# A change to a kernel

A Trainium2 kernel in raw Bass. Each change is traced through the code before it is run; then its result is given, and at the end why.

## The inputs

The reference program's inputs, by name, type and shape:

~~~text
x: float32 [4096, 512]
adj: int32 [4096, 4096]
L0_gnn_W: float32 [8, 512, 64]
L0_gnn_a1: float32 [8, 64]
L0_gnn_a2: float32 [8, 64]
L1_gnn_W: float32 [512, 512]
L1_gnn_a: float32 [1, 8, 128]
L2_gnn_W: float32 [512, 512]
L2_gnn_a_l: float32 [4, 128]
L2_gnn_a_r: float32 [4, 128]
L3_gnn_w_self: float32 [512, 512]
L3_gnn_w_neigh: float32 [512, 512]
~~~

## The kernel

This version passes the check below. Parts that the changes do not touch are left out, as marked.

~~~python
import concourse.bass as bass
from concourse import mybir
from contextlib import ExitStack
# ... lines 4 to 10 stand in the diff
AX = mybir.AxisListType
N = 4096
F = 512
P = 128
NC = N // P
KC = F // P
# ... lines 17 to 27 stand in the diff
    nc.all_engine_barrier()
def free_semaphores(nc, sems):
    nc.clear_and_free_semaphores(sems)
    nc.all_engine_barrier()
class Layer:
# ... lines 33 to 45 stand in the diff
        def sem(name):
            sems.append(nc.alloc_semaphore(name))
            return sems[-1]
# ... lines 49 to 58 stand in the diff
                for b in range(2):
                    sp.wait_ge(converted[b], ONE + t)
                    sp.dma_start(raw[b][:, :], adj[bass.ds((2 * t + b) * P, P), :]).then_inc(loaded[b], 16)
        @block.vector
        def _(dve):
            with dve.Fori(0, NC // 2) as t:
                for b in range(2):
                    dve.wait_ge(loaded[b], ONE + 16 * t + 16)
                    dve.wait_ge(bank_turned[b], ONE + 4 * t)
                    nc.vector.tensor_scalar(one[b][:, :], raw[b][:, :], 0.0, None, ALU.is_gt)\
# ... lines 69 to 96 stand in the diff
class Norm:
    def __init__(self, nc, sb, sem, G):
        self.nc, self.G = nc, G
# ... lines 100 to 110 left out
        self.ready = sem("x_ready")
    def rows(self, dve, g, x, b):
        nc, G, step, base = self.nc, self.G, self.step, ONE + self.STEPS * g
# ... lines 114 to 139 left out
    def rsqrt(self, act, g):
# ... lines 141 to 143 left out
        self.nc.scalar.activation(self.rs0[:, :], self.lnv[:, :], ACT.Exp, scale=-0.5).then_inc(self.rs0_ready, 1)
def add_elu(nc, dve, g, xg, og, neg, sems):
    dve.wait_ge(sems["added"], ONE + 2 * g)
    nc.vector.tensor_scalar(neg[:, :, :], og, 0.0, None, ALU.min).then_inc(sems["neg"], 1)
    nc.vector.scalar_tensor_tensor(xg, og, 0.0, xg, ALU.max, ALU.add).then_inc(sems["added"], 1)
    dve.wait_ge(sems["exp"], ONE + g + 1)
    dve.wait_ge(sems["added"], ONE + 2 * g + 1)
# ... lines 151 to 157 stand in the diff
    LOADS = 16 * (2 if ln else 1)
    ctx = ExitStack()
    with ctx:
        def sb(name, shape, dt):
            return ctx.enter_context(nc.sbuf_tensor(f"{name}_{number}", shape, dt))
        def ps(name, shape, dt):
            return ctx.enter_context(nc.psum_tensor(f"{name}_{number}", shape, dt))
        sems = []
        def sem(name):
            sems.append(nc.alloc_semaphore(f"{name}_{number}"))
            return sems[-1]
        w_sb = sb("w_sb", [P, KC, F], F32)
        wa_tmp = sb("wa_tmp", [P, KC, F], F32)
        a_bc = sb("a_bc", [P, 2, F], F32)
        wa = sb("wa", [P, KC, 2 * H], F32)
        x = sb("x", [P, 2, G, F], F32)
        if ln:
            o = sb("o", [P, 2, G, F], F32)
            neg = wa_tmp
            norm = Norm(nc, sb, sem, G)
            eluw = {k: sem(f"elu_{k}") for k in ("neg", "exp", "added")}
# ... lines 179 to 185 stand in the diff
        rho = sb("rho", [P, G, 2, H], F32)
        vf = [sb(f"vf{b}", [P, H, 2, D + 1], F32) for b in range(2)]
# ... lines 188 to 196 stand in the diff
        x_stored = [sem(f"x_stored{b}") for b in range(2)]
        turned = [sem(f"turned{b}") for b in range(2)]
        xT_ready = sem("xT_ready")
        f_done, f_copied = sem("f_done"), sem("f_copied")
        fT_done, fT_copied, fT_stored = sem("fT_done"), sem("fT_copied"), sem("fT_stored")
        wx_done, rho_step, v_ready = sem("wx_done"), sem("rho_step"), sem("v_ready")
        high_ready, low_ready = sem("high_ready"), sem("low_ready")
        v_stored = [sem(f"v_stored{b}") for b in range(2)]
        rf_step, rf_ready = sem("rf_step"), sem("rf_ready")
        start_at_one(nc, sems)
        block = ctx.enter_context(nc.Block())
# ... lines 208 to 210 left out
        f1_v = f1_dram[0:H, :].rearrange("h (g c p) -> g h c p", c=G, p=P)
        v_v = v_dram[:, 0:H * lay.VW].rearrange("(c p) m -> c p m", p=P)
# ... lines 213 to 230 left out
        def _(dve):
# ... lines 232 to 250 left out
            def values(g):
# ... lines 252 to 260 left out
                for c in range(G):
# ... lines 262 to 268 left out
                    nc.vector.tensor_copy(vf[b][:, :, :, D:D + 1],
# ... lines 270 to 278 stand in the diff
                    layernorm(2 * r + 1, r, 1)
# ... lines 280 to 285 left out
            else:
                with dve.Fori(0, NG) as g:
                    values(g)
# ... lines 289 to 294 stand in the diff
                if elu:
# ... lines 296 to 298 left out
            def turn(g, r, b):
                act.wait_ge(wx_done, ONE + G * g)
                for c in range(G):
                    act.wait_ge(turned[b], ONE + G * r + c + 1)
                    nc.scalar.activation(xT[:, c, :, :], pT[c % 2][:, :, :], ACT.Copy).then_inc(xT_ready, 1)
                act.wait_ge(f_done, ONE + g + 1)
                act.wait_ge(fT_done, ONE + g)
                nc.scalar.activation(fst[:, :, :], pF, ACT.Copy).then_inc(f_copied, 1)
                nc.scalar.activation(f12[:, bass.ds(G * g, G), 0:2 * H], pF, ACT.Copy).then_inc(f_copied, 1)
# ... lines 308 to 318 stand in the diff
                    act.dma_start(v_v[G * g + c], vh[c % 2][:, :, :, :, :].rearrange("p h k s d -> p (h k s d)"))\
                        .then_inc(v_stored[c % 2], 16)
                for c in range(G):
                    b = c % 2
                    act.wait_ge(v_stored[b], ONE + 16 * (2 * g + c // 2))
                    act.wait_ge(v_ready, ONE + 3 * (G * g + c) + 3)
                    nc.scalar.activation(vh[b][:, :, :, 0, :], vf[b][:, :, :, :], ACT.Copy).then_inc(high_ready, 1)
# ... lines 326 to 331 stand in the diff
            def rows(g, r, b):
# ... lines 333 to 335 left out
            rows(0, 0, 0)
# ... lines 337 to 350 left out
                    act.wait_ge(x_stored[b], ONE + 16 * (NG // 2))
# ... lines 352 to 358 stand in the diff
            with pool.Fori(0, NC // 2) as t:
                for b in range(2):
                    pool.wait_ge(high_ready, ONE + 2 * t + b + 1)
                    nc.gpsimd.tensor_tensor(vh[b][:, :, :, 1, :], vf[b][:, :, :, :], vh[b][:, :, :, 0, :], ALU.subtract)\
                        .then_inc(low_ready, 1)
        @block.tensor
        def _(pe):
            def group(g, r, b):
                for c in range(G):
# ... lines 368 to 375 left out
                    for kc in range(KC):
                        last = nc.tensor.transpose(pT[c % 2][:, kc, :], x[:, b, c, kc * P:(kc + 1) * P], ident[:, :])
                    last.then_inc(turned[b], 1)
                pe.wait_ge(f_copied, ONE + 4 * g)
                for c in range(G):
                    pe.wait_ge(xT_ready, ONE + G * g + c + 1)
# ... lines 382 to 414 stand in the diff
            return ctx.enter_context(nc.sbuf_tensor(f"{name}_{number}", shape, dt))
        sems = []
# ... lines 417 to 581 stand in the diff
    ctx = ExitStack()
    with ctx:
        def sb(name, shape, dt):
            return ctx.enter_context(nc.sbuf_tensor(f"{name}_{number}", shape, dt))
        r_bc = sb("r_bc", [P, F], F32)
# ... lines 587 to 593 stand in the diff
    with ctx:
        def sb(name, shape, dt):
            return ctx.enter_context(nc.sbuf_tensor(f"{name}_3a", shape, dt))
        def ps(name, shape, dt):
            return ctx.enter_context(nc.psum_tensor(f"{name}_3a", shape, dt))
        sems = []
        def sem(name):
            sems.append(nc.alloc_semaphore(f"{name}_3a"))
            return sems[-1]
# ... lines 603 to 609 left out
        xT = sb("xT", [P, 2, KC, P], F32)
# ... lines 611 to 614 left out
        pW = [ps(f"pW{b}", [P, F], F32) for b in range(2)]
# ... lines 616 to 620 left out
        turned = [sem(f"turned{b}") for b in range(2)]
# ... lines 622 to 624 left out
        block = ctx.enter_context(nc.Block())
# ... lines 626 to 630 left out
        def _(sp):
            for k, w in enumerate((w_self, w_neigh)):
                sp.dma_start(w_rows[:, k, :, :], w.rearrange("(c p) f -> p c f", p=P)).then_inc(w_loaded, 16)
            with sp.Fori(0, NG // 2) as r:
                for b in range(2):
                    sp.wait_ge(turned[b], ONE + G * r)
                    sp.wait_ge(x_stored[b], ONE + 16 * r)
                    sp.dma_start(x[:, b, :, :], x_v[2 * r + b]).then_inc(x_loaded[b], 16)
                    sp.dma_start(o[:, b, :, :], o_v[2 * r + b]).then_inc(x_loaded[b], 16)
# ... lines 640 to 691 left out
        def _(pe):
# ... lines 693 to 705 left out
            with pe.Fori(0, NG // 2) as r:
                for b in range(2):
                    g = 2 * r + b
                    for c in range(G):
# ... lines 710 to 716 left out
                        last.then_inc(turned[b], 1)
# ... lines 718 to 722 left out
                        for kc in range(KC):
                            last = nc.tensor.matmul(pW[c % 2][:, :], xT[:, c % 2, kc, :], wT[:, kc, :],
# ... lines 725 to 731 stand in the diff
            return ctx.enter_context(nc.sbuf_tensor(f"{name}_3b", shape, dt))
        sems = []
# ... lines 734 to 749 stand in the diff
            dve.wait_ge(split, ONE + 1)
            nc.vector.tensor_tensor(rest[:, 0, :], x0[:, :], parts[:, :, 0], ALU.subtract).then_inc(split, 1)
            dve.wait_ge(split, ONE + 2)
            nc.vector.tensor_copy(parts[:, :, 1], rest[:, 0, :]).then_inc(split, 1)
            dve.wait_ge(split, ONE + 3)
# ... lines 755 to 785 stand in the diff
    with ctx:
        def sb(name, shape, dt):
            return ctx.enter_context(nc.sbuf_tensor(f"{name}_3c", shape, dt))
        sems = []
        def sem(name):
            sems.append(nc.alloc_semaphore(f"{name}_3c"))
            return sems[-1]
# ... lines 793 to 796 left out
        stored = [sem(f"stored{b}") for b in range(2)]
        y_step, added = sem("y_step"), sem("added")
        start_at_one(nc, sems)
        block = ctx.enter_context(nc.Block())
        x_v = x_dram.rearrange("(g c p) f -> g p c f", c=G, p=P)
        y_v = y_dram.rearrange("(g c p) f -> g p c f", c=G, p=P)
        out_v = out.rearrange("(g c p) f -> g p c f", c=G, p=P)
        @block.sync
        def _(sp):
            with sp.Fori(0, NG // 2) as r:
                for b in range(2):
                    sp.wait_ge(stored[b], ONE + 16 * r)
                    sp.dma_start(x[:, b, :, :], x_v[2 * r + b]).then_inc(loaded[b], 16)
                    sp.dma_start(y[:, b, :, :], y_v[2 * r + b]).then_inc(loaded[b], 16)
        @block.scalar
        def _(act):
            with act.Fori(0, NG // 2) as r:
                for b in range(2):
                    g = 2 * r + b
                    norm.rsqrt(act, g)
                    act.wait_ge(norm.ready, ONE + G * g + G)
                    act.dma_start(out_v[g], x[:, b, :, :]).then_inc(stored[b], 16)
            for b in range(2):
                act.wait_ge(stored[b], ONE + 16 * (NG // 2))
        @block.vector
        def _(dve):
            with dve.Fori(0, NG // 2) as r:
                for b in range(2):
                    g = 2 * r + b
                    dve.wait_ge(loaded[b], ONE + 32 * r + 32)
                    for c in range(G):
                        nc.vector.scalar_tensor_tensor(y[:, b, c, :], r_bc[:, :], s_col[:, bass.ds(G * g + c, 1)],
                                                       y[:, b, c, :], ALU.mult, ALU.add).then_inc(y_step, 1)
# ... lines 830 to 833 left out
                    norm.rows(dve, g, x, b)
    free_semaphores(nc, sems)
def gat_kernel(nc, x, adj, W0, a1, a2, W1, a, W2, a_l, a_r, w_self, w_neigh, out):
    def dram(name, shape, dt):
        return nc.dram_tensor(name, shape, dt, kind="Internal").ap()
# ... lines 839 to 857 stand in the diff
            def _(pool):
                nc.gpsimd.memset(ident[:, :], 0.0).then_inc(made, 1)
                nc.gpsimd.memset(ident_bf[:, :], 0.0).then_inc(made, 1)
                pool.wait_ge(made, 2)
                for m in (ident, ident_bf):
                    nc.gpsimd.affine_select(out=m[:, :], in_=m[:, :], compare_op=ALU.not_equal, fill=1.0, base=0,
# ... lines 864 to 883 stand in the diff
    import numpy as np
# ... lines 885 to 897 left out
~~~

## The check

Each version is built for the chip and then run in the instruction-level simulator with its race detector on. The run must end, and the outputs must be finite and agree with the reference within bounds. A version can fail by a data race, a semaphore race, a deadlock, NaN or inf, wrong values, a read of memory that it has not written, or a refusal by the build. The simulator fills memory that was never written with NaN and refuses most reads of bytes that still belong to an earlier tile.

## Change 1, to the kernel above

~~~diff
--- before.py
+++ after.py
@@ -4,7 +4,6 @@
 F32 = mybir.dt.float32
 BF16 = mybir.dt.bfloat16
 F16 = mybir.dt.float16
-I8 = mybir.dt.int8
 I32 = mybir.dt.int32
 ALU = mybir.AluOpType
 ACT = mybir.ActivationFunctionType
@@ -17,11 +16,8 @@
 EPS = 1e-5
 SLOPE = 0.2
 VSCALE = 512.0
-IB = 1024
-NIB = N // IB
-CB = IB // P
-PASSES = 4
 ONE = 1
+TINY = 1e-30
 def start_at_one(nc, sems):
     for s in sems:
         nc.gpsimd.sem_inc(s, ONE)
@@ -33,13 +29,20 @@
     def __init__(self, heads):
         self.H = heads
         self.D = F // heads
-        self.HP = heads // PASSES
         self.VW = 2 * 2 * (self.D + 1)
-def load_adjacency(nc, adj, code, ident_bf):
+        self.CPB = 512 // (2 * (self.D + 1))
+        if self.CPB == 3:
+            self.CPB = 2
+        self.IB = 8 * self.CPB * P
+        self.NIB = N // self.IB
+        self.CB = self.IB // P
+def load_adjacency(nc, adj, mask, mask_dram, ident_bf):
     ctx = ExitStack()
     with ctx:
         raw = [ctx.enter_context(nc.sbuf_tensor(f"adj_raw{b}", [P, N], I32)) for b in range(2)]
         one = [ctx.enter_context(nc.sbuf_tensor(f"adj_one{b}", [P, N], BF16)) for b in range(2)]
+        G = 4
+        odd = [ctx.enter_context(nc.sbuf_tensor(f"adj_odd{b}", [P, NC // 2, G * P], BF16)) for b in range(2)]
         turned = [[ctx.enter_context(nc.psum_tensor(f"adj_turned{b}{g}", [P, 8, P], BF16)) for g in range(4)]
                   for b in range(2)]
         sems = []
@@ -49,10 +52,12 @@
         loaded = [sem(f"adj_loaded{b}") for b in range(2)]
         converted = [sem(f"adj_converted{b}") for b in range(2)]
         bank_turned = [sem(f"adj_bank_turned{b}") for b in range(2)]
-        coded_dve = [sem(f"adj_coded_dve{b}") for b in range(2)]
-        coded_act = [sem(f"adj_coded_act{b}") for b in range(2)]
+        kept = [sem(f"adj_kept{b}") for b in range(2)]
+        staged = [sem(f"adj_staged{b}") for b in range(2)]
+        stored = [sem(f"adj_stored{s}") for s in range(2)]
         start_at_one(nc, sems)
         block = ctx.enter_context(nc.Block())
+        dram_v = mask_dram.rearrange("c p (g i) -> g p c i", i=G * P)
         @block.sync
         def _(sp):
             with sp.Fori(0, NC // 2) as t:
@@ -69,28 +74,34 @@
                         .then_inc(converted[b], 1)
                     for g in range(2):
                         dve.wait_ge(bank_turned[b], ONE + 4 * t + g + 1)
-                        nc.vector.tensor_scalar(code[:, 8 * g:8 * g + 8, bass.ds((2 * t + b) * P, P)],
-                                                turned[b][g][:, :, :], 2.0, -1.0, ALU.mult, ALU.add)\
-                            .then_inc(coded_dve[b], 1)
+                        nc.vector.tensor_copy(mask[:, 8 * g:8 * g + 8, bass.ds((2 * t + b) * P, P)],
+                                              turned[b][g][:, :, :]).then_inc(kept[b], 1)
         @block.scalar
         def _(act):
-            with act.Fori(0, NC // 2) as t:
-                for b in range(2):
-                    for g in range(2, 4):
-                        act.wait_ge(bank_turned[b], ONE + 4 * t + g + 1)
-                        nc.scalar.activation(code[:, 8 * g:8 * g + 8, bass.ds((2 * t + b) * P, P)],
-                                             turned[b][g][:, :, :], ACT.Copy, bias=-1.0, scale=2.0)\
-                            .then_inc(coded_act[b], 1)
+            with act.Fori(0, NC // (2 * G)) as t:
+                for s in range(2):
+                    act.wait_ge(stored[s], ONE + 16 * t)
+                    for c in range(G):
+                        b = c % 2
+                        for g in range(2, 4):
+                            act.wait_ge(bank_turned[b], ONE + 4 * (4 * t + 2 * s + c // 2) + g + 1)
+                            nc.scalar.activation(odd[s][:, 8 * (g - 2):8 * (g - 2) + 8, c * P:(c + 1) * P],
+                                                 turned[b][g][:, :, :], ACT.Copy).then_inc(staged[b], 1)
+                    for b in range(2):
+                        act.wait_ge(staged[b], ONE + 2 * (4 * t + 2 * s + 2))
+                    act.dma_start(dram_v[2 * t + s], odd[s][:, :, :]).then_inc(stored[s], 16)
+            for s in range(2):
+                act.wait_ge(stored[s], ONE + 16 * (NC // (2 * G)))
         @block.tensor
         def _(pe):
             with pe.Fori(0, NC // 2) as t:
                 for b in range(2):
                     pe.wait_ge(converted[b], ONE + t + 1)
-                    pe.wait_ge(coded_dve[b], ONE + 2 * t)
-                    pe.wait_ge(coded_act[b], ONE + 2 * t)
+                    pe.wait_ge(kept[b], ONE + 2 * t)
+                    pe.wait_ge(staged[b], ONE + 2 * t)
                     for g in range(4):
                         for c in range(8):
-                            j = (8 * g + c) * P
+                            j = (2 * (8 * (g % 2) + c) + g // 2) * P
                             last = nc.tensor.transpose(turned[b][g][:, c, :], one[b][:, j:j + P], ident_bf[:, :])
                         last.then_inc(bank_turned[b], 1)
     free_semaphores(nc, sems)
@@ -151,7 +162,7 @@
     nc.vector.scalar_tensor_tensor(xg, neg[:, :, :], -1.0, xg, ALU.add, ALU.add).then_inc(sems["added"], 1)
 def prepare(nc, lay, number, x_in, attn, elu, w, a_src, a_dst, x_out, v_dram, f1_dram, cols, ident):
     H, D = lay.H, lay.D
-    f12, beta, rowf = cols
+    f12, beta, ndelta, rowf = cols
     G = 4
     NG = NC // G
     ln = attn is not None
@@ -179,7 +190,7 @@
             x_ready = norm.ready
         xT = sb("xT", [P, G, KC, P], F32)
         fst = sb("fst", [P, G, 2 * H], F32)
-        fT = sb("fT", [2 * H, G, P], F32)
+        fT = sb("fT", [2 * H, G, P], I32)
         ebd = sb("ebd", [P, G, 2, H], F32)
         ebr = sb("ebr", [P, G, 2, H], BF16)
         rec = sb("rec", [P, G, 2, H], F32)
@@ -188,9 +199,10 @@
         vh = [sb(f"vh{b}", [P, H, 2, 2, D + 1], F16) for b in range(2)]
         rfm = sb("rfm", [P, NC, H, 2], F32)
         pT = [ps(f"pT{b}", [P, KC, P], F32) for b in range(2)]
-        pW = [ps(f"pW{b}", [P, F], F32) for b in range(2)]
+        pW = [ps(f"pW{c}", [P, F], F32) for c in range(G)]
         pF = ps("pF", [P, G, P], F32)[:, :, 0:2 * H]
-        pFT = ps("pFT", [P, G, P], F32)[0:2 * H, :, :]
+        pFT_f = ps("pFT", [P, G, P], F32)[0:2 * H, :, :]
+        pFT = pFT_f.bitcast(I32)
         w_loaded, a_loaded = sem("w_loaded"), sem("a_loaded")
         wa_step, wa_ready = sem("wa_step"), sem("wa_ready")
         x_loaded = [sem(f"x_loaded{b}") for b in range(2)]
@@ -270,9 +282,12 @@
                                           rho[:, c, :, :].rearrange("p k (h o) -> p h k o", o=1)).then_inc(v_ready, 1)
                     dve.wait_ge(wx_done, ONE + G * g + c + 1)
                     for k in range(2):
-                        nc.vector.tensor_tensor(vf[b][:, :, k, 0:D], pW[b][:, :].rearrange("p (h o) -> p h o", h=H),
+                        nc.vector.tensor_tensor(vf[b][:, :, k, 0:D], pW[c][:, :].rearrange("p (h o) -> p h o", h=H),
                                                 rho[:, c, k, :].rearrange("p (h o) -> p h o", o=1).to_broadcast([P, H, D]), ALU.mult)\
                             .then_inc(v_ready, 1)
+                dve.wait_ge(fT_done, ONE + g + 1)
+                dve.wait_ge(fT_stored, ONE + 16 * g)
+                nc.vector.tensor_scalar(fT[:, :, :], pFT, -2, None, ALU.bitwise_and).then_inc(fT_copied, 1)
             if ln:
                 layernorm(0, 0, 0)
                 with dve.Fori(0, NG // 2 - 1) as r:
@@ -289,6 +304,11 @@
             f1 = f12[:, :, 0:H]
             for k, s in enumerate((1.0 - SLOPE, SLOPE - 1.0)):
                 nc.vector.tensor_scalar(rfm[:, :, :, k], f1, s, 0.0, ALU.mult, ALU.min).then_inc(rf_step, 1)
+            f2 = f12[:, :, H:2 * H]
+            nc.vector.tensor_scalar(f2, f2, TINY, None, ALU.add).then_inc(rf_step, 1)
+            nc.vector.tensor_scalar(ndelta[:, :, 0:H], beta[:, :, 1, 0:H], -1.0, None, ALU.mult).then_inc(rf_step, 1)
+            dve.wait_ge(rf_step, ONE + 4)
+            nc.vector.tensor_scalar(f2.bitcast(I32), f2.bitcast(I32), 1, None, ALU.bitwise_or).then_inc(rf_step, 1)
         @block.scalar
         def _(act):
             def rsqrt(g):
@@ -308,11 +328,6 @@
                 act.wait_ge(rho_step, ONE + 4 * g)
                 nc.scalar.activation(ebd[:, :, 0, :], pF[:, :, H:2 * H], ACT.Exp).then_inc(f_copied, 1)
                 nc.scalar.activation(ebd[:, :, 1, :], pF[:, :, H:2 * H], ACT.Exp, scale=SLOPE).then_inc(f_copied, 1)
-                act.wait_ge(fT_done, ONE + g + 1)
-                act.wait_ge(fT_stored, ONE + 16 * g)
-                nc.scalar.activation(fT[:, :, :], pFT, ACT.Copy).then_inc(fT_copied, 1)
-                act.wait_ge(fT_copied, ONE + g + 1)
-                act.dma_start(f1_v[g], fT[0:H, :, :]).then_inc(fT_stored, 16)
             def high(g):
                 def store(c):
                     act.wait_ge(low_ready, ONE + G * g + c + 1)
@@ -326,6 +341,8 @@
                     if c:
                         store(c - 1)
                 store(G - 1)
+                act.wait_ge(fT_copied, ONE + g + 1)
+                act.dma_start(f1_v[g], fT[0:H, :, :].bitcast(F32)).then_inc(fT_stored, 16)
             def store_rows(g, r, b):
                 act.wait_ge(x_ready, ONE + G * (g + 1))
                 act.dma_start(xo_v[g], x[:, b, :, :]).then_inc(x_stored[b], 16)
@@ -352,7 +369,7 @@
             act.wait_ge(fT_stored, ONE + 16 * NG)
             for b in range(2):
                 act.wait_ge(v_stored[b], ONE + 16 * (NC // 2))
-            act.wait_ge(rf_step, ONE + 2)
+            act.wait_ge(rf_step, ONE + 5)
             nc.scalar.activation(rowf[:, :, 0:2 * H], rfm[:, :, :, :].rearrange("p c h k -> p c (h k)"), ACT.Exp).then_inc(rf_ready, 1)
         @block.gpsimd
         def _(pool):
@@ -382,33 +399,31 @@
                     for kc in range(KC):
                         last = nc.tensor.matmul(pF[:, c, :], xT[:, c, kc, :], wa[:, kc, :], start=kc == 0, stop=kc == KC - 1)
                 last.then_inc(f_done, 1)
+                for c in range(G):
+                    if c == 0:
+                        pe.wait_ge(v_ready, ONE + 3 * G * g)
+                    for kc in range(KC):
+                        last = nc.tensor.matmul(pW[c][:, :], xT[:, c, kc, :], w_sb[:, kc, :],
+                                                start=kc == 0, stop=kc == KC - 1)
+                    last.then_inc(wx_done, 1)
                 pe.wait_ge(f_copied, ONE + 4 * g + 1)
                 pe.wait_ge(fT_copied, ONE + g)
                 for c in range(G):
-                    last = nc.tensor.transpose(pFT[:, c, :], fst[:, c, :], ident[:, :])
+                    last = nc.tensor.transpose(pFT_f[:, c, :], fst[:, c, :], ident[:, :])
                 last.then_inc(fT_done, 1)
-                for c in range(G):
-                    if c < 2:
-                        pe.wait_ge(v_ready, ONE + 3 * G * g)
-                    else:
-                        pe.wait_ge(v_ready, ONE + 3 * (G * g + c - 1))
-                    for kc in range(KC):
-                        last = nc.tensor.matmul(pW[c % 2][:, :], xT[:, c, kc, :], w_sb[:, kc, :],
-                                                start=kc == 0, stop=kc == KC - 1)
-                    last.then_inc(wx_done, 1)
             pe.wait_ge(wa_step, ONE + 4)
             with pe.Fori(0, NG // 2) as r:
                 for b in range(2):
                     group(2 * r + b, r, b)
     free_semaphores(nc, sems)
-def attend(nc, lay, number, code, v_dram, f1_dram, attn, cols, ident_bf):
-    H, D, HP, VW = lay.H, lay.D, lay.HP, lay.VW
-    f12, beta, rowf = cols
+def attend(nc, lay, number, mask, mask_dram, v_dram, f1_dram, attn, cols, ident_bf):
+    H, D, VW, IB, NIB, CB, CPB = lay.H, lay.D, lay.VW, lay.IB, lay.NIB, lay.CB, lay.CPB
+    f12, beta, ndelta, rowf = cols
     D1 = D + 1
-    PW = HP * VW
-    BLOCKS = PASSES * NIB
-    PAIRS = NC // 2
-    VL = 8
+    NB = CB // CPB
+    BLOCKS = H * NIB
+    U = 4
+    ROUNDS = NC // U
     ctx = ExitStack()
     with ctx:
         def sb(name, shape, dt):
@@ -417,165 +432,203 @@
         def sem(name):
             sems.append(nc.alloc_semaphore(f"{name}_{number}"))
             return sems[-1]
-        val = sb("val", [P, NC, PW], F16)
-        f1b = [sb(f"f1b{b}", [P, HP, IB], F32) for b in range(2)]
-        mask = [sb(f"mask{b}", [P, IB], BF16) for b in range(2)]
-        y = [sb(f"y{b}", [P, HP, IB], BF16) for b in range(2)]
-        S = [sb(f"S{b}", [P, HP, IB], BF16) for b in range(2)]
-        T = [sb(f"T{b}", [P, HP, IB], BF16) for b in range(2)]
-        part = sb("part", [P, 2, CB, HP, D1], F32)
-        rden = sb("rden", [P, CB, HP], F32)
-        res = part[:, 1, :, :, :].rearrange("p c h d -> p (c h d)")[:, 0:CB * HP * D]\
-            .rearrange("p (c h d) -> p c h d", c=CB, h=HP)
-        acc = ctx.enter_context(nc.psum_tensor(f"acc_{number}", [P, CB, 512], F32))
+        val = sb("val", [P, NC, VW], F16)
+        f1b = [sb(f"f1b{b}", [P, 1, IB], F32) for b in range(2)]
+        odd = [sb(f"odd{k}", [P, IB], BF16) for k in range(U // 2)]
+        y = [sb(f"y{u}", [P, IB], BF16) for u in range(U)]
+        S = [sb(f"S{b}", [P, IB], BF16) for b in range(2)]
+        T = [sb(f"T{b}", [P, IB], BF16) for b in range(2)]
+        part = sb("part", [P, 2, NB, CPB, D1], F32)
+        res = part[:, 1, :, :, :].rearrange("p n q d -> p (n q d)")[:, 0:CB * D]
+        rden = sb("rden", [P, NB, CPB], F32)
+        acc = ctx.enter_context(nc.psum_tensor(f"acc_{number}", [P, NB, 512], F32))
         v_loaded = sem("val_loaded")
         f1_loaded = [sem(f"f1_loaded{b}") for b in range(2)]
-        f1_used = [sem(f"f1_used{b}") for b in range(2)]
-        mask_loaded = [nc.alloc_semaphore(f"mask_loaded{b}_{number}") for b in range(2)]
-        from_zero = list(mask_loaded)
-        y_ready = [sem(f"y_ready{b}") for b in range(2)]
-        z_ready = [sem(f"z_ready{b}") for b in range(2)]
-        st_ready = [sem(f"st_ready{b}") for b in range(2)]
-        st_used = [sem(f"st_used{b}") for b in range(2)]
+        odd_loaded = [sem(f"odd_loaded{k}") for k in range(U // 2)]
+        y_ready = [sem(f"y_ready{u}") for u in range(U)]
+        z_ready = [sem(f"z_ready{u}") for u in range(U)]
+        s_ready = [sem(f"s_ready{u}") for u in range(U)]
+        t_ready = [sem(f"t_ready{u}") for u in range(U)]
+        st_used = [sem(f"st_used{u}") for u in range(U)]
         acc_read, sum_step, res_ready, res_stored = sem("acc_read"), sem("sum_step"), sem("res_ready"), sem("res_stored")
         start_at_one(nc, sems)
         block = ctx.enter_context(nc.Block())
-        v_v = v_dram.rearrange("(q c p) m -> q p c m", c=NC // VL, p=P)
+        v_v = v_dram[:, 0:H * VW].rearrange("(q c p) m -> q p c m", c=U, p=P)
         out_v = attn.rearrange("(b c p) f -> b p c f", c=CB, p=P)
         @block.sync
         def _(sp):
-            def f1_load(m, b):
-                sp.dma_start(f1b[b][:, :, :],
-                             f1_dram[bass.ds(m // NIB * HP, HP), bass.ds(m % NIB * IB, IB)].partition_broadcast(P))\
+            def f1_load(h, ib, b):
+                sp.dma_start(f1b[b][:, :, :], f1_dram[bass.ds(h, 1), ib * IB:(ib + 1) * IB].partition_broadcast(P))\
                     .then_inc(f1_loaded[b], 16)
-            def v_load(p, q):
-                sp.dma_start(val[:, q * (NC // VL):(q + 1) * (NC // VL), :], v_v[q][:, :, bass.ds(p * PW, PW)])\
-                    .then_inc(v_loaded, 16)
-            def store(m):
+            def v_load(h, q):
+                sp.dma_start(val[:, bass.ds(q * U, U), :], v_v[q][:, :, bass.ds(h * VW, VW)]).then_inc(v_loaded, 16)
+            def odd_loads(m, ib, jq):
+                for k in range(U // 2):
+                    sp.wait_ge(z_ready[2 * k + 1], ONE + m * ROUNDS + jq)
+                    sp.dma_start(odd[k][:, :], mask_dram[2 * jq + k][:, ib * IB:(ib + 1) * IB])\
+                        .then_inc(odd_loaded[k], 16)
+            def next_values(h, m, q):
+                for u in range(U):
+                    sp.wait_ge(st_used[u], ONE + m * ROUNDS + q + 1)
+                v_load(h + 1, q)
+            def store(h, ib, m):
                 sp.wait_ge(res_ready, ONE + m + 1)
-                sp.dma_start(out_v[m % NIB][:, :, bass.ds(m // NIB * P, P)],
-                             res.rearrange("p c h d -> p c (h d)")).then_inc(res_stored, 16)
-            f1_load(0, 0)
-            for q in range(VL):
+                sp.dma_start(out_v[ib][:, :, bass.ds(h * D, D)], res.rearrange("p (c d) -> p c d", c=CB)).then_inc(res_stored, 16)
+            def head(h, first, last):
+                for ib in range(NIB):
+                    m = h * NIB + ib
+                    odd_loads(m, ib, 1)
+                    if not (first and ib == 0):
+                        if ib == 0:
+                            next_values(h - 1, m - 1, ROUNDS - 1)
+                            store(h - 1, NIB - 1, m - 1)
+                        else:
+                            store(h, ib - 1, m - 1)
+                        if not (last and ib == NIB - 1):
+                            for u in range(U):
+                                sp.wait_ge(y_ready[u], ONE + ROUNDS * m)
+                            if ib == NIB - 1:
+                                f1_load(h + 1, 0, 0)
+                            else:
+                                f1_load(h, ib + 1, (ib + 1) % 2)
+                    with sp.Fori(2, ROUNDS) as jq:
+                        odd_loads(m, ib, jq)
+                        if ib == NIB - 1 and not last:
+                            next_values(h, m, jq - 2)
+                    if not (last and ib == NIB - 1):
+                        odd_loads(m + 1, (ib + 1) % NIB, 0)
+                        if ib == NIB - 1:
+                            next_values(h, m, ROUNDS - 2)
+            f1_load(0, 0, 0)
+            odd_loads(0, 0, 0)
+            for q in range(ROUNDS):
                 v_load(0, q)
-            f1_load(1, 1)
-            with sp.Fori(0, PASSES - 1) as p:
-                for ib in range(NIB):
-                    m = p * NIB + ib
-                    if ib == NIB - 1:
-                        for q in range(VL):
-                            for b in range(2):
-                                sp.wait_ge(st_used[b], ONE + PAIRS * m + (q + 1) * PAIRS // VL)
-                            v_load(p + 1, q)
-                    sp.wait_ge(f1_used[ib % 2], ONE + p * (NIB // 2) + ib // 2 + 1)
-                    f1_load(m + 2, ib % 2)
-                    store(m)
-            for ib in range(NIB):
-                m = (PASSES - 1) * NIB + ib
-                if ib < NIB - 2:
-                    sp.wait_ge(f1_used[ib % 2], ONE + (PASSES - 1) * (NIB // 2) + ib // 2 + 1)
-                    f1_load(m + 2, ib % 2)
-                store(m)
+            f1_load(0, 1, 1)
+            head(0, True, False)
+            with sp.Fori(1, H - 1) as h:
+                head(h, False, False)
+            head(H - 1, False, True)
+            store(H - 1, NIB - 1, BLOCKS - 1)
             sp.wait_ge(res_stored, ONE + 16 * BLOCKS)
-        @block.gpsimd
-        def _(pool):
-            with pool.Fori(0, PASSES) as p:
-                with pool.Fori(0, NIB) as ib:
-                    with pool.Fori(0, PAIRS) as jj:
-                        for b in range(2):
-                            r = (p * NIB + ib) * PAIRS + jj
-                            pool.wait_ge(z_ready[b], ONE + HP * r)
-                            pool.dma_start(mask[b][:, :], code[:, 2 * jj + b, bass.ds(ib * IB, IB)])\
-                                .then_inc(mask_loaded[b], 16)
         @block.scalar
         def _(act):
-            with act.Fori(0, PASSES) as p:
-                with act.Fori(0, NIB // 2) as i2:
-                    for s in range(2):
-                        act.wait_ge(f1_loaded[s], ONE + 16 * (p * (NIB // 2) + i2) + 16)
-                        with act.Fori(0, PAIRS) as jj:
-                            for b in range(2):
-                                r = (p * NIB + 2 * i2 + s) * PAIRS + jj
-                                act.wait_ge(st_ready[b], ONE + 2 * HP * r)
-                                for h in range(HP):
-                                    nc.scalar.activation(y[b][:, h, :], f1b[s][:, h, :], ACT.Relu,
-                                                         bias=f12[:, 2 * jj + b, bass.ds(H + p * HP + h, 1)])\
-                                        .then_inc(y_ready[b], 1)
-                        for b in range(2):
-                            act.wait_ge(y_ready[b], ONE + HP * PAIRS * (p * NIB + 2 * i2 + s + 1))
-                        act.sem_inc(f1_used[s], 1)
+            def sign(m, s, jq, u):
+                h, R = m // NIB, m * ROUNDS + jq
+                act.wait_ge(s_ready[u], ONE + R)
+                act.wait_ge(t_ready[u], ONE + R)
+                nc.scalar.activation(y[u][:, :], f1b[s][:, 0, :], ACT.Sign, bias=f12[:, U * jq + u, bass.ds(H + h, 1)])\
+                    .then_inc(y_ready[u], 1)
+            def t_part(m, jq):
+                h, R, u = m // NIB, m * ROUNDS + jq, U - 1
+                act.wait_ge(z_ready[u], ONE + R + 1)
+                act.wait_ge(st_used[u - 2], ONE + R + 1)
+                nc.scalar.activation(T[u % 2][:, :], y[u][:, :], ACT.Relu, scale=ndelta[:, U * jq + u, bass.ds(h, 1)])\
+                    .then_inc(t_ready[u], 1)
+            def rounds(m, s, last):
+                for u in range(1, U):
+                    sign(m, s, 0, u)
+                with act.Fori(1, ROUNDS) as jq:
+                    sign(m, s, jq, 0)
+                    t_part(m, jq - 1)
+                    for u in range(1, U):
+                        sign(m, s, jq, u)
+                if not last:
+                    act.wait_ge(f1_loaded[1 - s], ONE + 16 * ((m + 1) // 2) + 16)
+                    sign(m + 1, 1 - s, 0, 0)
+                t_part(m, ROUNDS - 1)
+            act.wait_ge(f1_loaded[0], ONE + 16)
+            sign(0, 0, 0, 0)
+            with act.Fori(0, BLOCKS // 2 - 1) as m2:
+                for s in range(2):
+                    rounds(2 * m2 + s, s, False)
+            for s in range(2):
+                rounds(BLOCKS - 2 + s, s, s == 1)
         @block.vector
         def _(dve):
-            def pair(m, jj):
-                p = m // NIB
-                for b in range(2):
-                    r = m * PAIRS + jj
-                    dve.wait_ge(mask_loaded[b], 16 * r + 16)
-                    for h in range(HP):
-                        dve.wait_ge(y_ready[b], ONE + HP * r + h + 1)
-                        nc.vector.tensor_tensor(y[b][:, h, :], y[b][:, h, :], mask[b][:, :], ALU.min)\
-                            .then_inc(z_ready[b], 1)
-                    dve.wait_ge(st_used[b], ONE + r)
-                    for h in range(HP):
-                        dve.wait_ge(z_ready[b], ONE + HP * r + h + 1)
-                        for k, (M, op) in enumerate(((S, ALU.is_gt), (T, ALU.is_equal))):
-                            nc.vector.tensor_scalar(M[b][:, h, :], y[b][:, h, :], 0.0,
-                                                    beta[:, 2 * jj + b, k, bass.ds(p * HP + h, 1)], op, ALU.mult)\
-                                .then_inc(st_ready[b], 1)
+            def masked(m, jq, u):
+                ib, R = m % NIB, m * ROUNDS + jq
+                if u % 2:
+                    dve.wait_ge(odd_loaded[u // 2], ONE + 16 * R + 16)
+                    chunk = odd[u // 2][:, :]
+                else:
+                    chunk = mask[:, 2 * jq + u // 2, bass.ds(ib * IB, IB)]
+                dve.wait_ge(y_ready[u], ONE + R + 1)
+                nc.vector.tensor_tensor(y[u][:, :], y[u][:, :], chunk, ALU.mult).then_inc(z_ready[u], 1)
+            def matrices(m, jq, u):
+                h, R = m // NIB, m * ROUNDS + jq
+                dve.wait_ge(z_ready[u], ONE + R + 1)
+                dve.wait_ge(st_used[(u + 2) % U], ONE + R + u // 2)
+                nc.vector.tensor_scalar(S[u % 2][:, :], y[u][:, :], 0.0, beta[:, U * jq + u, 0, bass.ds(h, 1)],
+                                        ALU.max, ALU.mult).then_inc(s_ready[u], 1)
+                if u < U - 1:
+                    nc.vector.tensor_scalar(T[u % 2][:, :], y[u][:, :], 0.0, ndelta[:, U * jq + u, bass.ds(h, 1)],
+                                            ALU.min, ALU.mult).then_inc(t_ready[u], 1)
+            def half(m, jq, k, follows):
+                for u in (2 * k, 2 * k + 1):
+                    if u < U - 1:
+                        masked(m, jq, u + 1)
+                    elif follows is not None:
+                        masked(*follows, 0)
+                    matrices(m, jq, u)
             def normalise(m):
-                p, ib = m // NIB, m % NIB
-                for b in range(2):
-                    dve.wait_ge(st_used[b], ONE + PAIRS * m + PAIRS)
+                h, ib = m // NIB, m % NIB
+                for u in range(U):
+                    dve.wait_ge(st_used[u], ONE + ROUNDS * m + ROUNDS)
                 dve.wait_ge(sum_step, ONE + 2 * m)
                 dve.wait_ge(res_stored, ONE + 16 * m)
                 for k in range(2):
                     nc.vector.tensor_tensor(part[:, k, :, :, :],
-                                            acc[:, :, 0:2 * HP * D1].rearrange("p c (h k d) -> p k c h d", k=2, d=D1)[:, k],
-                                            rowf[:, bass.ds(ib * CB, CB), bass.ds(p * 2 * HP, 2 * HP)]
-                                            .rearrange("p c (h k o) -> p k c h o", k=2, o=1)[:, k]
-                                            .to_broadcast([P, CB, HP, D1]), ALU.mult).then_inc(acc_read, 1)
+                                            acc[:, :, 0:CPB * 2 * D1].rearrange("p n (q k d) -> p k n q d", q=CPB, k=2)[:, k],
+                                            rowf[:, bass.ds(ib * CB, CB), bass.ds(2 * h + k, 1)]
+                                            .rearrange("p (n q) o -> p n q o", q=CPB)
+                                            .to_broadcast([P, NB, CPB, D1]), ALU.mult).then_inc(acc_read, 1)
                 dve.wait_ge(acc_read, ONE + 2 * m + 2)
                 nc.vector.tensor_tensor(part[:, 0, :, :, :], part[:, 0, :, :, :], part[:, 1, :, :, :], ALU.add)\
                     .then_inc(sum_step, 1)
                 dve.wait_ge(sum_step, ONE + 2 * m + 1)
                 nc.vector.reciprocal(rden[:, :, :], part[:, 0, :, :, D]).then_inc(sum_step, 1)
                 dve.wait_ge(sum_step, ONE + 2 * m + 2)
-                nc.vector.tensor_tensor(res, part[:, 0, :, :, 0:D],
-                                        rden[:, :, :].rearrange("p c (h o) -> p c h o", o=1).to_broadcast([P, CB, HP, D]),
-                                        ALU.mult).then_inc(res_ready, 1)
-            pair(0, 0)
+                nc.vector.tensor_tensor(res.rearrange("p (n q d) -> p n q d", n=NB, q=CPB), part[:, 0, :, :, 0:D],
+                                        rden[:, :, :].rearrange("p n (q o) -> p n q o", o=1)
+                                        .to_broadcast([P, NB, CPB, D]), ALU.mult).then_inc(res_ready, 1)
+            def rest_of(m, follows):
+                half(m, 0, 1, (m, 1))
+                with dve.Fori(1, ROUNDS - 1) as jq:
+                    half(m, jq, 0, None)
+                    half(m, jq, 1, (m, jq + 1))
+                half(m, ROUNDS - 1, 0, None)
+                half(m, ROUNDS - 1, 1, follows)
+            masked(0, 0, 0)
+            half(0, 0, 0, None)
             with dve.Fori(0, BLOCKS - 1) as m:
-                with dve.Fori(1, PAIRS) as jj:
-                    pair(m, jj)
-                pair(m + 1, 0)
+                rest_of(m, (m + 1, 0))
+                half(m + 1, 0, 0, None)
                 normalise(m)
-            with dve.Fori(1, PAIRS) as jj:
-                pair(BLOCKS - 1, jj)
+            rest_of(BLOCKS - 1, None)
             normalise(BLOCKS - 1)
         @block.tensor
         def _(pe):
             with pe.Fori(0, BLOCKS) as m:
                 pe.wait_ge(acc_read, ONE + 2 * m)
-                pe.wait_ge(v_loaded, ONE + 16 * VL * (m // NIB + 1))
-                for c in range(CB):
-                    nc.tensor.matmul(acc[:, c, 510:512], ident_bf[:, :], ident_bf[:, 0:2], start=True, stop=True,
+                for n in range(NB):
+                    nc.tensor.matmul(acc[:, n, 510:512], ident_bf[:, :], ident_bf[:, 0:2], start=True, stop=True,
                                      skip_group_check=True)
-                with pe.Fori(0, PAIRS) as jj:
-                    for b in range(2):
-                        r = m * PAIRS + jj
-                        for h in range(HP):
-                            for k, M in enumerate((S, T)):
-                                pe.wait_ge(st_ready[b], ONE + 2 * HP * r + 2 * h + k + 1)
-                                for c in range(CB):
-                                    at = (2 * h + k) * D1
-                                    for part_of in range(2):
-                                        v0 = (2 * (2 * h + k) + part_of) * D1
-                                        last = nc.tensor.matmul(acc[:, c, at:at + D1], M[b][:, h, c * P:(c + 1) * P],
-                                                                val[:, 2 * jj + b, v0:v0 + D1], start=False, stop=False,
-                                                                skip_group_check=True)
-                        last.then_inc(st_used[b], 1)
-    free_semaphores(nc, sems + from_zero)
-def last_layer(nc, x_in, attn, w_self, w_neigh, code, y_dram, x_dram, out, ident, ident_bf):
+                with pe.Fori(0, ROUNDS) as jq:
+                    pe.wait_ge(v_loaded, ONE + 16 * (ROUNDS * (m // NIB) + jq + 1))
+                    R = m * ROUNDS + jq
+                    for u in range(U):
+                        for k, (M, ready) in enumerate(((S, s_ready), (T, t_ready))):
+                            pe.wait_ge(ready[u], ONE + R + 1)
+                            for c in range(CB):
+                                at = (2 * (c % CPB) + k) * D1
+                                for part_of in range(2):
+                                    v0 = (2 * k + part_of) * D1
+                                    last = nc.tensor.matmul(acc[:, c // CPB, at:at + D1], M[u % 2][:, c * P:(c + 1) * P],
+                                                            val[:, U * jq + u, v0:v0 + D1], start=False, stop=False,
+                                                            skip_group_check=True)
+                        last.then_inc(st_used[u], 1)
+    free_semaphores(nc, sems)
+def last_layer(nc, x_in, attn, w_self, w_neigh, mask, mask_dram, y_dram, x_dram, out, ident, ident_bf):
     number = 3
     G = 4
     NG = NC // G
@@ -587,7 +640,7 @@
         x0 = sb("x0", [P, NC], F32)
         s_col = sb("s_col", [P, NC], F32)
         self_product(nc, G, NG, x_in, attn, w_self, w_neigh, y_dram, x_dram, ident, r_bc, x0)
-        neighbour_sums(nc, code, ident_bf, x0, s_col)
+        neighbour_sums(nc, mask, mask_dram, ident_bf, x0, s_col)
         combine(nc, G, NG, y_dram, x_dram, r_bc, s_col, out)
 def self_product(nc, G, NG, x_in, attn, w_self, w_neigh, y_dram, x_dram, ident, r_bc, x0):
     ctx = ExitStack()
@@ -725,7 +778,7 @@
                                                     start=kc == 0, stop=kc == KC - 1)
                         last.then_inc(y_done, 1)
     free_semaphores(nc, sems)
-def neighbour_sums(nc, code, ident_bf, x0, s_col):
+def neighbour_sums(nc, mask, mask_dram, ident_bf, x0, s_col):
     ctx = ExitStack()
     with ctx:
         def sb(name, shape, dt):
@@ -734,16 +787,21 @@
         def sem(name):
             sems.append(nc.alloc_semaphore(f"{name}_3b"))
             return sems[-1]
-        CUT = 2432
         parts = sb("parts", [P, NC, 3], BF16)
         rest = sb("rest", [P, 2, NC], F32)
-        ones = [sb(f"ones{b}", [P, N], BF16) for b in range(2)]
+        odd = [sb(f"odd{b}", [P, N], BF16) for b in range(2)]
         acc = ctx.enter_context(nc.psum_tensor("acc_3b", [P, NC, 16], F32))
-        split, dve_ones, act_ones = sem("split"), sem("dve_ones"), sem("act_ones")
+        split, summed = sem("split"), sem("summed")
+        odd_loaded = [sem(f"odd_loaded{b}") for b in range(2)]
         used = [sem(f"used{b}") for b in range(2)]
-        summed = sem("summed")
         start_at_one(nc, sems)
         block = ctx.enter_context(nc.Block())
+        @block.sync
+        def _(sp):
+            with sp.Fori(0, NC // 4) as t:
+                for b in range(2):
+                    sp.wait_ge(used[b], ONE + t)
+                    sp.dma_start(odd[b][:, :], mask_dram[2 * t + b]).then_inc(odd_loaded[b], 16)
         @block.vector
         def _(dve):
             nc.vector.tensor_copy(parts[:, :, 0], x0[:, :]).then_inc(split, 1)
@@ -755,31 +813,23 @@
             nc.vector.tensor_tensor(rest[:, 1, :], rest[:, 0, :], parts[:, :, 1], ALU.subtract).then_inc(split, 1)
             dve.wait_ge(split, ONE + 4)
             nc.vector.tensor_copy(parts[:, :, 2], rest[:, 1, :]).then_inc(split, 1)
-            with dve.Fori(0, NC // 2) as t:
-                for b in range(2):
-                    dve.wait_ge(used[b], ONE + t)
-                    nc.vector.tensor_scalar(ones[b][:, 0:CUT], code[:, 2 * t + b, 0:CUT], 0.0, None, ALU.max).then_inc(dve_ones, 1)
             for b in range(2):
-                dve.wait_ge(used[b], ONE + NC // 2)
+                dve.wait_ge(used[b], ONE + NC // 4)
             nc.vector.tensor_reduce(s_col[:, :], acc[:, :, 0:3], AX.X, ALU.add).then_inc(summed, 1)
-        @block.scalar
-        def _(act):
-            with act.Fori(0, NC // 2) as t:
-                for b in range(2):
-                    act.wait_ge(used[b], ONE + t)
-                    nc.scalar.activation(ones[b][:, CUT:N], code[:, 2 * t + b, CUT:N], ACT.Relu).then_inc(act_ones, 1)
         @block.tensor
         def _(pe):
+            def chunk(stationary, j):
+                for c in range(NC):
+                    last = nc.tensor.matmul(acc[:, c, 0:3], stationary[:, c * P:(c + 1) * P], parts[:, j, :],
+                                            start=False, stop=False, skip_group_check=True)
+                return last
             nc.tensor.matmul(acc[:, NC - 1, 14:16], ident_bf[:, :], ident_bf[:, 0:2], start=True, stop=True, skip_group_check=True)
             pe.wait_ge(split, ONE + 5)
-            with pe.Fori(0, NC // 2) as t:
-                for b in range(2):
-                    pe.wait_ge(dve_ones, ONE + 2 * t + b + 1)
-                    pe.wait_ge(act_ones, ONE + 2 * t + b + 1)
-                    for c in range(NC):
-                        last = nc.tensor.matmul(acc[:, c, 0:3], ones[b][:, c * P:(c + 1) * P], parts[:, 2 * t + b, :],
-                                                start=False, stop=False, skip_group_check=True)
-                    last.then_inc(used[b], 1)
+            with pe.Fori(0, NC // 4) as t:
+                for b in range(2):
+                    chunk(mask[:, 2 * t + b, :], 4 * t + 2 * b)
+                    pe.wait_ge(odd_loaded[b], ONE + 16 * t + 16)
+                    chunk(odd[b], 4 * t + 2 * b + 1).then_inc(used[b], 1)
     free_semaphores(nc, sems)
 def combine(nc, G, NG, y_dram, x_dram, r_bc, s_col, out):
     ctx = ExitStack()
@@ -839,19 +889,21 @@
     f1_dram = dram("f1_rows", (8, N), F32)
     v_dram = dram("values", (N, 8 * 4 * 65), F16)
     attn = dram("attended", (N, F), F32)
+    mask_dram = dram("mask_odd", (NC // 2, P, N), BF16)
     y_dram = dram("self_products", (N, F), F32)
     rows = [dram(f"rows{k}", (N, F), F32) for k in range(2)]
     ctx = ExitStack()
     with ctx:
         def sb(name, shape, dt):
             return ctx.enter_context(nc.sbuf_tensor(name, shape, dt))
-        code = sb("code", [P, NC, N], I8)
+        mask = sb("mask", [P, NC // 2, N], BF16)
         f12 = sb("f12", [P, NC, 16], F32)
         beta = sb("beta", [P, NC, 2, 8], BF16)
         rowf = sb("rowf", [P, NC, 16], F32)
+        ndelta = sb("ndelta", [P, NC, 8], F32)
         ident = sb("ident", [P, P], F32)
         ident_bf = sb("ident_bf", [P, P], BF16)
-        cols = (f12, beta, rowf)
+        cols = (f12, beta, ndelta, rowf)
         made = ctx.enter_context(nc.semaphore("ident_made"))
         with nc.Block() as block:
             @block.gpsimd
@@ -864,20 +916,20 @@
                                             pattern=[[-1, P]], channel_multiplier=1).then_inc(made, 1)
                 pool.wait_ge(made, 4)
         eight, four = Layer(8), Layer(4)
-        load_adjacency(nc, adj, code, ident_bf)
+        load_adjacency(nc, adj, mask, mask_dram, ident_bf)
         w0 = [W0[:, k * P:(k + 1) * P, :].rearrange("h k o -> k h o") for k in range(KC)]
         w1 = [W1[k * P:(k + 1) * P, :] for k in range(KC)]
         w2 = [W2[k * P:(k + 1) * P, :] for k in range(KC)]
         flat = [a1.rearrange("h o -> (h o)"), a2.rearrange("h o -> (h o)")]
         prepare(nc, eight, 0, x, None, False, w0, *flat, None, v_dram, f1_dram, cols, ident)
-        attend(nc, eight, 0, code, v_dram, f1_dram, attn, cols, ident_bf)
+        attend(nc, eight, 0, mask, mask_dram, v_dram, f1_dram, attn, cols, ident_bf)
         flat = [a[0, :, k * 64:(k + 1) * 64] for k in range(2)]
         prepare(nc, eight, 1, x, attn, False, w1, *flat, rows[0], v_dram, f1_dram, cols, ident)
-        attend(nc, eight, 1, code, v_dram, f1_dram, attn, cols, ident_bf)
+        attend(nc, eight, 1, mask, mask_dram, v_dram, f1_dram, attn, cols, ident_bf)
         flat = [m.rearrange("h o -> (h o)") for m in (a_l, a_r)]
         prepare(nc, four, 2, rows[0], attn, True, w2, *flat, rows[1], v_dram, f1_dram, cols, ident)
-        attend(nc, four, 2, code, v_dram, f1_dram, attn, cols, ident_bf)
-        last_layer(nc, rows[1], attn, w_self, w_neigh, code, y_dram, rows[0], out, ident, ident_bf)
+        attend(nc, four, 2, mask, mask_dram, v_dram, f1_dram, attn, cols, ident_bf)
+        last_layer(nc, rows[1], attn, w_self, w_neigh, mask, mask_dram, y_dram, rows[0], out, ident, ident_bf)
 _INS = ['x', 'adj', 'L0_gnn_W', 'L0_gnn_a1', 'L0_gnn_a2', 'L1_gnn_W', 'L1_gnn_a', 'L2_gnn_W', 'L2_gnn_a_l', 'L2_gnn_a_r',
         'L3_gnn_w_self', 'L3_gnn_w_neigh']
 def kernel(**inputs):
~~~

### Trace

1. The hunks, in order.
- Header: `I8`, `IB`, `PASSES` go; `TINY` comes; `Layer` now holds `CPB`, `IB`, `NIB`, `CB`.
- `load_adjacency`: the int8 `code` becomes bf16 `mask` (even chunks, SBUF) and `mask_dram` (odd chunks, via `odd`), with `kept`, `staged`, `stored`.
- `prepare`: four `pW` banks, int32 `fT`, `fT` copied by the vector engine, its store moved to the end of `high`, `ndelta` and edited `f2` columns.
- `attend`: rewritten as one head at a time, with slots `y[4]`, `S[2]`, `T[2]`, `odd[2]` and per-u semaphores.
- `neighbour_sums`: even chunks come from `mask`, odd ones by DMA.
- `gat_kernel`: new tensors and arguments.

2. Space. Persistent bytes: mask 131072, f12 2048, beta 1024, rowf 2048, ndelta 1024, identities 768, total 137984. Eight-head `attend` adds val 16640, f1b 16384, odd 8192, y 16384, S and T 16384, part 8320, rden 64, which is 82368; the sum is 220352. `load_adjacency` adds 32768 + 16384 + 32768, summing to 219904. Both exceed the approximate 208 KiB usable figure. The old `attend` needed 136960 + 86720 = 223680 and built, so the allocator's limit here is at least that, and both new sums are below it. `prepare` grows by 1024; its total cannot be formed because Norm's buffers are unseen. PSUM: `prepare` has 2 + 4 + 1 + 1 = 8 banks, `acc` 8 banks.

3. Adjacency. Do the scalar engine's counts match the PE's rows? Row block 8t+4s+c gives PE trip 4t+2s+c//2, the expression in the wait. At t=0, s=0 the store waits `staged[b]` at ONE+4, after two chunks of two copies; at t=3, s=1 it waits ONE+32, the total. Bank reuse waits `kept` and `staged` at ONE+2t, and `odd[s]` reuse waits `stored[s]` at ONE+16t. For g=0,1 `j` selects chunks 0,2,..,30, and for g=2,3 chunks 1,3,..,31, matching `mask[:, 8*g...]` and `odd`. The final wait is ONE+64 for four stores per slot. Counts agree.

4. `prepare`, cycle suspected. PE group g waits `v_ready` at 12g, runs the four wx chunks, waits `f_copied` at 4g+1, then transposes into `pFT_f`. The vector engine takes all four wx chunks, then `fT_done` at g+1 and `fT_stored` at 16g. That store is issued at the end of `high(g-1)` after `fT_copied` at g, raised by `values(g-1)`. Every dependency points backwards; `pW` rewrites are covered by `v_ready`, `fst` by `fT_done`, `pFT` by `fT_copied`. The body of scalar `rows` is left out.

5. The tie-breaking. `fT` clears the low bit of f1 and the `f2` column sets it, after `dve.wait_ge(rf_step, ONE + 4)`: two rfm ops, the add and ndelta make four. The sum therefore cannot be an exact zero, and Sign is ±1. Raw-bit immediates are allowed by the Trainium skill page on DVE scalar operands. `beta`'s writer is left out; that order is not guessed at.

6. `attend` arithmetic. y = sign × mask is in {-1,0,1}. S = max(y,0)·beta0; T = min(y,0)·(-beta1), and the scalar form Relu(ndelta·y) gives the same. Columns: with D=64, CPB=2, `at` ends at 260; with D=128, 258; both stay clear of 510. The 510:512 matmul with start=True clears the bank's bits, so later start=False writes first overwrite. With D=64, `res` uses 1024 of 1040 elements.

7. `attend` slots. Matrices at u=0 wait `st_used[2]` at ONE+R, at u=2 `st_used[0]` at ONE+R+1; the scalar T at u=3 waits `st_used[1]` at ONE+R+1. `y[u]` is rewritten only after `s_ready` and `t_ready`. `odd[k]` is reloaded after `z_ready[2k+1]`, one load in flight per semaphore. `f1b` reuse waits all four `y_ready` at ONE+8m, and each f1 slot has its own semaphore. These close.

8. Cycle at a block edge: SP's `odd_loads(m, ib, 1)` needs `z_ready[3]`, which the vector engine makes after `normalise(m-1)`; that needs store m-2, already issued in SP's previous block. Value quarter 7 for a new head follows, and PE needs it only in round 7. No cycle appears.

9. `v_loaded`. SP runs `for q in range(ROUNDS): v_load(0, q)`, eight DMAs with no wait between them, each `.then_inc(v_loaded, 16)`. The old PE waited once per pass at `ONE + 16 * VL * (m // NIB + 1)`, the total of everything issued. The new PE waits at `ONE + 16 * (ROUNDS * (m // NIB) + jq + 1)`: 17 for jq=0, 33 for jq=1, up to 129 for jq=7. Is 17 proof that q=0 landed? With eight loads in flight, sixteen increments can come from several of them, for example 12 from q=0 and 4 from q=1. The skill's DMA page states that completion is not FIFO per issuing engine, and that two in-flight DMAs sharing one semaphore can pass the lower threshold while the earlier data are stale. Being issued on one SP queue therefore gives these increments no order.

10. Does another wait cover it? PE's other waits in round 0 are `s_ready[0]` and `t_ready[0]`, made from f1, mask and beta; none depends on `val`. SP never waits for `v_loaded` between loads. Only jq=7 waits for the full 129. Later heads issue through `next_values`, which waits `st_used`, meaning the old values were read, not that the previous load has landed. So round 0 of the first block has a wait that different increments can meet, and its matmul on `val[:, U*jq+u, ...]` is not ordered after its own load.

11. `neighbour_sums`: chunk 4t+2b is `mask` index 2t+b, and chunk 4t+2b+1 is `mask_dram[2t+b]`; per-slot `odd_loaded` and `used` at ONE+t agree, with the final wait at ONE+8.

12. Weighing. Arithmetic, slots and block-edge waits close. The one open place is the shared `v_loaded` counter with intermediate thresholds, present from the first block of the first layer. It should be reported as a semaphore race; the uncertainty is whether the detector treats loads of one queue as ordered, in which case the version would pass.

Verdict before the run: it fails with a semaphore race (chance of passing: 37 in 100).

### Result

The version failed with a semaphore race.

~~~text
SemaphoreRace: PE (I-11261) waits for semaphore $101 val_loaded_0 >= 17, which can be met by SP (I-1182) (incremented it to 17) and also by SP (I-1189) (incremented it to 129): on hardware the wait may pass after either.
~~~

## Trying a fix

Steps 9 and 10 already found this fault. The 17 is PE's threshold at `jq` = 0, the start value plus one load; 129 is the total after eight loads of `val_loaded_0`. A repair must let each load start only after the previous one's full increment. Waiting inside `v_load` also covers `next_values`, keeping the per-round waits.

~~~diff
--- before.py
+++ after.py
@@ -462,4 +462,5 @@
                     .then_inc(f1_loaded[b], 16)
             def v_load(h, q):
+                sp.wait_ge(v_loaded, ONE + 16 * (ROUNDS * h + q))
                 sp.dma_start(val[:, bass.ds(q * U, U), :], v_v[q][:, :, bass.ds(h * VW, VW)]).then_inc(v_loaded, 16)
             def odd_loads(m, ib, jq):
~~~

Loads run in the order q = 0 to 7 of each head, so load number ROUNDS * h + q waits for exactly all earlier ones. Any later increment is ordered after those that PE's threshold counts. The new wait depends only on loads already issued, so it adds no cycle; no memory or semaphore is added. The remaining risk is a second fault that this race hid, in the left-out lines or the numerics. Chance of passing: 83 in 100.

The patched version passed the check.

The run confirms that the added wait in `v_load` ends the race and brings no deadlock; the patched version was not run on a chip. It cures the fault. "A repair must let each load start only after the previous one's full increment" is too strong: a semaphore for each load, with PE waiting on it, would also serve. The patch gives up the overlap among the value loads, and whatever SP issues behind one of the new waits is held until that wait passes.

## Why change 1 failed

For a wait for at least a count of DMA increments, an increment that it did not count is safe only when it is ordered after the wait or after the increments that the wait counted. The loads after the first had neither order. The rule agrees with the Trainium skill's DMA page: completion is not FIFO per issuing engine, and loads sharing a semaphore can fill a lower threshold with data still stale. By that page a chip can be harmed too; not run.

The old kernel was protected because PE waited for the total of everything issued, `ONE + 16 * VL * (m // NIB + 1)`. The next pass's loads waited on `st_used` from the pass's last block, so they came after PE had passed that wait.

The trace in hindsight. The forecast was right, for the right cause; steps 9 and 10 decided it. Three details are wrong, none of which changes the verdict. Step 9 says that the old PE waited once per pass, but that wait stands in the loop over `m`, so it ran in every block, with a threshold that changed once per pass. Step 10 names only `s_ready[0]` and `t_ready[0]`, but round 0 waits for all four values of u; none of those depends on `val` either. Step 8 speaks of a value quarter, but each head has eight value loads, so each is an eighth. The result settles the doubt in step 12: the detector does not treat the increments of `v_loaded` by these loads of one SP queue as ordered for PE's wait. The patched version, which keeps the rest of the rewrite and adds no buffer, shows for the build and the simulator that the space of step 2 suffices and that the waits of steps 4 and 8 do not deadlock. Step 2 could not form the total of `prepare`, since Norm's buffers are not printed; step 4 rested on the omitted scalar `rows`, step 5 on the unprinted writer of `beta`.

To carry over. When several DMAs increment one semaphore and a wait counts only some of them, check every increment that the wait does not count. Each must be ordered after the wait or after the increments that the wait counts; otherwise reaching the threshold does not prove that the counted DMAs have landed.
